# A change to a kernel

A Trainium2 kernel in raw Bass. Each change is traced through the code before it is run; then its result is given, and at the end why.

## The inputs

From the reference program:

~~~python
kernel_name = 'mk_decoder_postln_d1_seqx_r8_3f331e'
~~~

The reference program's inputs, by name, type and shape:

~~~text
x: float32 [4, 512, 128]
ctx_768: float32 [4, 77, 96]
L0_attn_w_x: float32 [128, 128]
L0_attn_b_x: float32 [128]
L0_attn_w_y: float32 [128, 128]
L0_attn_b_y: float32 [128]
L0_attn_conv_w: float32 [4, 128]
L0_attn_conv_b: float32 [128]
L0_attn_gi_w: float32 [128, 128]
L0_attn_gi_b: float32 [128]
L0_attn_ga_w: float32 [128, 128]
L0_attn_ga_b: float32 [128]
L0_attn_a_param: float32 [128]
L0_xattn_Wq: float32 [128, 128]
L0_xattn_bq: float32 [128]
L0_xattn_Wk: float32 [96, 128]
L0_xattn_bk: float32 [128]
L0_xattn_Wv: float32 [96, 128]
L0_xattn_bv: float32 [128]
L0_xattn_Wo: float32 [128, 128]
L0_xattn_bo: float32 [128]
L0_ffn_fc1_A: float32 [32, 128, 64]
L0_ffn_fc1_B: float32 [32, 64, 512]
L0_ffn_fc2_A: float32 [32, 512, 64]
L0_ffn_fc2_B: float32 [32, 64, 128]
L0_ffn_fc1_logits: float32 [32]
L0_ffn_fc2_logits: float32 [32]
~~~

## The kernel

This version passes the check below. Parts that the changes do not touch are left out, as marked.

~~~python
from contextlib import ExitStack
import numpy as np
import concourse.bass as bass
from concourse import mybir
ALU = mybir.AluOpType
ACT = mybir.ActivationFunctionType
F32 = mybir.dt.float32
F32R = mybir.dt.float32r
AX_X = mybir.AxisListType.X
P = 128
B, T, D = 4, 512, 128
TPB = T // P
NT = B * TPB
M, DC = 77, 96
H = 16
HD = D // H
HH = H // 2
HALF = HH * M
NG = H // 4
QUAD = 4 * M
RT = -(-HALF // P)
PADW = RT * P
VC = HD + 1
NP_, R, F = 32, 64, 512
KT = NP_ * R // P
FT = F // P
TW = 4
C_GATE = 8.0
CLAMP = 10000.0
SCALE = float(HD) ** -0.5
EPS = 1e-5
V_CW, V_BX, V_BY, V_CB, V_GIB, V_GAB, V_AP, V_BQ, V_BO, V_BQS = 0, 4, 5, 6, 7, 8, 9, 10, 11, 12
V_N = V_BQS + NG
W_X, W_Y, W_GI, W_GA, W_Q, W_O, W_QS = range(7)
W_N = W_QS + NG
def build(nc, xT, vecs, wpack, kvpack, logits, a1T, b1, a2T, b2, ident, hmask, vmask, out):
    with ExitStack() as ctx:
        def sb(name, shape, dt=F32):
            return ctx.enter_context(nc.sbuf_tensor(name, shape, dt))
        def sem(name):
            return ctx.enter_context(nc.semaphore(name))
# ... lines 42 to 49 left out
        x2n = aa[:].rearrange("p b (t d) -> p (b t) d", d=D)
        x2T = yy
# ... lines 52 to 54 left out
        idn = sb("idn", [P, P])
# ... lines 56 to 62 left out
        a1 = sb("a1", [P, KT, D])
# ... lines 64 to 66 left out
        w1 = sb("w1", [P, F])
        w2 = sb("w2", [P, FT, D])
# ... lines 69 to 78 left out
        oT = late[0:HH * VC, H * M + 4 * PADW:H * M + 4 * PADW + 2 * P]
        mx = sb("mx", [P, H])
        mc = sb("mc", [P, H])
        rden = sb("rden", [P, 2, H])
        st = sb("st", [P, 2, TPB, 6])
        mv = sb("mv", [P, 2, TPB, 2])
        ve = sb("ve", [P, 2, TPB])
        rs = sb("rs", [P, 2, TPB])
        nb = sb("nb", [P, 2, TPB])
        st3 = sb("st3", [P, TPB, 6])
        mv3 = sb("mv3", [P, TPB, 2])
        ve3 = sb("ve3", [P, TPB])
        rs3 = sb("rs3", [P, TPB])
        mhalf = sb("mhalf", [P, TPB])
        ot = a1[:, 0:2 * TPB].rearrange("p (s t) d -> p s t d", t=TPB)
        rr = a1[:, 2 * TPB:3 * TPB]
        on = a1[:, 3 * TPB:3 * TPB + 2]
        onT = a1[:, 3 * TPB + 2:4 * TPB]
        hT = b1s[:, 0:2 * FT].rearrange("p (s f) t -> p s f t", f=FT)
        ps = ctx.enter_context(nc.psum_tensor("ps", [P, 8, 512], F32))
        bank = [ps[:, i, :] for i in range(8)]
        flat = ps[:].rearrange("p a c -> p (a c)")
        SC = flat[:, 0:H * M]
        PT = flat[:, 3 * 512:3 * 512 + PADW]
        OB, MB, FB = bank[5], bank[6], bank[7]
        HC = HH * VC
        KPS = ps[:, 4:4 + NG - 1, :]
        AT, AN, TA = OB[0:HC, 0:2 * P], FB[:, 0:H * VC], FB[:, 256:256 + P]
        ld = {n: sem(f"ld_{n}") for n in ("vec", "x0", "x1", "x2", "x3", "w", "w2", "kv", "lg", "a1",
                                          "b1a", "b1b", "b2", "a2a", "a2b", "id", "hm", "vm")}
        s_const = sem("const_ready")
        s_abs = sem("abs_a_param")
        s_sp_e = sem("softplus_exp")
        s_sp_l = sem("softplus_ln")
        s_nsp = sem("neg_softplus_ready")
        s_lmax = sem("logit_max")
        s_lexp = sem("logit_exp")
        s_wsel = sem("primitive_weights")
# ... lines 117 to 163 left out
        s_pt = sem("turned_probs_ready")
        s_ot = sem("attention_channel_major")
        s_ots = sem("attention_in_sbuf")
        s_o = sem("attention_token_major")
        s_on = sem("attention_normed")
        s_ontps = sem("attention_turned")
        s_ont = sem("turned_attention_ready")
        s_rps = sem("r2_in_psum")
        s_var = sem("variance_ready")
        s_rstd = sem("rstd_ready")
        s_x2n = sem("ln2_ready")
        s_x2tps = sem("ln2_turned")
        s_x2t = sem("ln2_channel_major")
        s_hps = sem("hidden_in_psum")
        s_h = sem("hidden_ready")
        s_fps = sem("ffn_in_psum")
        s_r3 = sem("r3_ready")
        s_out = sem("output_ready")
        s_st = [sem(f"output_stored_{i}") for i in range(B)]
        s_var3 = sem("variance3_ready")
        s_rstd3 = sem("rstd3_ready")
        s_gin = sem("gated_input")
        s_pad = sem("probs_padding_zeroed")
        s_st2 = sem("ln2_statistics")
        s_dve = sem("vector_step")
        s_pool = sem("pool_step")
        block = ctx.enter_context(nc.Block())
        Q0_BANKS = (0, 1, 2, 6)
        Y_BANKS = (2, 3, 7, 1)
        @block.sync
        def _(sp):
            sp.dma_start(w[:, 0:2], wpack[:, 0:2]).then_inc(ld["w"], 16)
            sp.dma_start(xc[:, 0], xT[:, 0]).then_inc(ld["x0"], 16)
            sp.dma_start(vec[:], vecs).then_inc(ld["vec"], 16)
            sp.dma_start(lg[:], logits.partition_broadcast(P)).then_inc(ld["lg"], 16)
            for b in range(1, B):
                sp.dma_start(xc[:, b], xT[:, b]).then_inc(ld[f"x{b}"], 16)
            sp.dma_start(kvp[:], kvpack).then_inc(ld["kv"], 16)
            sp.dma_start(w[:, 2:], wpack[:, 2:]).then_inc(ld["w2"], 16)
            sp.dma_start(vm[:], vmask).then_inc(ld["vm"], 16)
            sp.dma_start(a1[:], a1T).then_inc(ld["a1"], 16)
            sp.dma_start(hm[:], hmask).then_inc(ld["hm"], 16)
            sp.dma_start(b1s[:, 0:KT // 2], b1[:, 0:KT // 2]).then_inc(ld["b1a"], 16)
            sp.dma_start(b2s[:], b2).then_inc(ld["b2"], 16)
            sp.dma_start(idn[:], ident).then_inc(ld["id"], 16)
            sp.dma_start(b1s[:, KT // 2:], b1[:, KT // 2:]).then_inc(ld["b1b"], 16)
            sp.dma_start(a2[:, 0:KT // 2], a2T[:, 0:KT // 2]).then_inc(ld["a2a"], 16)
            sp.dma_start(a2[:, KT // 2:], a2T[:, KT // 2:]).then_inc(ld["a2b"], 16)
            for b in range(1, B):
                sp.wait_ge(s_qh, b)
                sp.wait_ge(s_ql, b)
                if b >= 2:
                    sp.wait_ge(s_sps, TPB * (b - 1))
                for i, part in enumerate((qh, qh, ql, ql)):
                    for g in range(NG):
                        sp.dma_start(qs[32 * i:32 * i + 32, b % 2, g].bitcast(F32),
                                     part[32 * g:32 * g + 32, b].bitcast(F32)).then_inc(s_qs[b % 2], 16)
            for b in range(B):
                sp.wait_ge(s_out, b + 1)
                sp.dma_start(out[b].rearrange("(t p) d -> p t d", p=P), ot[:, b % 2]).then_inc(s_st[b], 16)
            for b in range(B):
                sp.wait_ge(s_st[b], 16)
        @block.tensor
        def _(pe):
            mm = nc.tensor.matmul
            def branch_x(b):
                pe.wait_ge(ld[f"x{b}"], 16)
                if b >= 2:
                    pe.wait_ge(s_x1, b - 1)
                mm(bank[b % 2], w[:, W_X], xc[:, b], start=True, stop=True).then_inc(s_x1ps, 1)
            def branch_y(b):
                if b == 3:
                    pe.wait_ge(s_x1, 4)
                mm(bank[Y_BANKS[b]], w[:, W_Y], xc[:, b], start=True, stop=True).then_inc(s_yps, 1)
            pe.wait_ge(ld["w"], 16)
            for b in range(2):
# ... lines 240 to 259 left out
            def gates(b):
                pe.wait_ge(s_x2, b + 1)
                if b == 0:
                    pe.wait_ge(ld["w2"], 16)
                    pe.wait_ge(s_x1, B)
                if b == 1:
                    pe.wait_ge(s_y, B)
                if b >= 2:
                    pe.wait_ge(s_gx, b - 1)
                mm(bank[b % 2], w[:, W_GI], x2[:, b], start=True, stop=True).then_inc(s_gxps, 1)
                if b == 0:
                    pe.wait_ge(s_y, 2)
                if b >= 2:
                    pe.wait_ge(s_ga, b - 1)
                mm(bank[2 + b % 2], w[:, W_GA], x2[:, b], start=True, stop=True).then_inc(s_gaps, 1)
            def values(b):
                if b == 0:
                    pe.wait_ge(s_kl, 1)
                if b >= 2:
                    pe.wait_ge(s_vhat, b - 1)
                for i in range(RT):
                    at = (i * P) % M
                    o = bank[5 + b % 2][:, i * D:(i + 1) * D] if i < RT - 1 else bank[4][:, b * D:(b + 1) * D]
                    last = mm(o, ctxr[:, b, at:at + P], wv, start=True, stop=True)
                last.then_inc(s_vps, 1)
            def compose_w1(lo, hi):
                for k in range(lo, hi):
                    if k == 0:
                        pe.wait_ge(s_a1w, 1)
                        pe.wait_ge(s_y, B)
                    if k % (KT // 2) == 0:
                        pe.wait_ge(ld["b1a" if k == 0 else "b1b"], 16)
                    last = mm(FB, a1[:, k], b1s[:, k], start=(k == 0), stop=(k == KT - 1))
                    if k == KT - 1:
                        last.then_inc(s_w1ps, 1)
            def compose_w2(lo, hi):
                for n in range(lo, hi):
                    j, k = divmod(n, KT)
                    if n == 0:
                        pe.wait_ge(s_w1, 1)
                        pe.wait_ge(s_b2w, 1)
                    if j == 0 and k % (KT // 2) == 0:
                        pe.wait_ge(ld["a2a" if k == 0 else "a2b"], 16)
                    last = mm(FB[:, j * D:(j + 1) * D], a2[:, k, j * P:(j + 1) * P], b2s[:, k],
                              start=(k == 0), stop=(k == KT - 1))
                    if n == FT * KT - 1:
                        last.then_inc(s_w2ps, 1)
# ... lines 307 to 319 left out
            def turn_ln1(b):
                pe.wait_ge(s_x1n, b + 1)
                if b == 0:
                    pe.wait_ge(s_vhat, B)
                if b >= 1:
                    pe.wait_ge(s_x1t, b)
                for i in range(TPB):
                    last = nc.tensor.transpose(OB[:, i * P:(i + 1) * P], x1n[:, b * TPB + i], idn[:])
                last.then_inc(s_x1tps, 1)
            def stack_q0():
                pe.wait_ge(s_x1t, 1)
                pe.wait_ge(s_gx, B)
                pe.wait_ge(s_ga, B)
                for g in range(NG):
                    mm(bank[Q0_BANKS[g]], w[:, W_QS + g], x2[:, 0], start=True, stop=True).then_inc(s_q0ps, 1)
            def project_q(b):
                pe.wait_ge(s_x1t, b + 1)
                if b == 1:
                    pe.wait_ge(s_q0l, NG)
                else:
                    pe.wait_ge(s_ql, b - 1)
                mm(MB, w[:, W_Q], x2[:, b], start=True, stop=True).then_inc(s_qps, 1)
            gates(0)
            gates(1)
# ... lines 344 to 358 left out
            def scores(t):
                b = t // TPB
                if t == 0:
                    pe.wait_ge(s_q0h, NG)
                    pe.wait_ge(s_q0l, NG)
                elif t % TPB == 0:
                    pe.wait_ge(s_qs[b % 2], 16 * 4 * NG * (2 if b == 3 else 1))
                if t % TPB == 0:
                    pe.wait_ge(s_ks, b + 1)
                if t >= 1:
                    pe.wait_ge(s_z, t)
                for g in range(NG):
                    lo = g * QUAD
                    while lo < (g + 1) * QUAD:
                        hi = min((g + 1) * QUAD, (lo // 512 + 1) * 512)
                        last = mm(SC[:, lo:hi], qs[:, b % 2, g, (t % TPB) * P:(t % TPB + 1) * P],
                                  ks[:, b, g, lo - g * QUAD:hi - g * QUAD], start=True, stop=True)
                        lo = hi
                last.then_inc(s_sps, 1)
            def turn_probs(t, f):
                n = 2 * t + f
                pe.wait_ge(s_p, n + 1)
                if n == 0:
                    pe.wait_ge(s_x1n, B)
                    pe.wait_ge(s_pad, 1)
                else:
                    pe.wait_ge(s_pt, n)
                for i in range(RT):
                    last = nc.tensor.transpose(PT[:, i * P:(i + 1) * P], pb[:, f, i * P:(i + 1) * P], idn[:])
                last.then_inc(s_ptps, 1)
            def weigh_values(t, f):
                pe.wait_ge(s_pt, 2 * t + f + 1)
                if t == 0 and f == 0:
                    pe.wait_ge(s_x1t, B)
                    pe.wait_ge(s_ones, 1)
                if t >= 1 and f == 0:
                    pe.wait_ge(s_ots, t)
                for i in range(RT):
                    last = mm(AT[:, f * P:(f + 1) * P], vhat[:, t // TPB, f, i].rearrange("p h c -> p (h c)"),
                              ptb[:, f, i * P:(i + 1) * P], start=(i == 0), stop=(i == RT - 1))
                last.then_inc(s_ot, 1)
            def turn_back(t):
                if t == 0:
                    pe.wait_ge(s_w2, 1)
                else:
                    pe.wait_ge(s_ont, t)
                pe.wait_ge(s_ots, t + 1)
                for f in range(2):
                    last = nc.tensor.transpose(AN[:, f * HC:(f + 1) * HC], oT[:, f * P:(f + 1) * P], idn[0:HC, 0:HC])
                last.then_inc(s_o, 1)
            def turn_attention(t):
                pe.wait_ge(s_on, t + 1)
                nc.tensor.transpose(TA, on[:, t % 2], idn[:]).then_inc(s_ontps, 1)
            def project(t):
                c = slice((t % TPB) * P, (t % TPB + 1) * P)
                pe.wait_ge(s_ont, t + 1)
                if t == 0:
                    pe.wait_ge(s_ql, B - 1)
                    pe.wait_ge(s_x1b, B)
                else:
                    pe.wait_ge(s_x2n, t)
                pe.wait_ge(s_ont, t + 1)
                mm(MB[:, 0:P], xc[:, t // TPB, c], idn[:], start=True, stop=False)
                mm(MB[:, 0:P], onT[:, t % 2], w[:, W_O], start=False, stop=True).then_inc(s_rps, 1)
            turn_r1(2)
            compose_w2(0, 8)
# ... lines 425 to 431 left out
            compose_w2(28, 34)
            project_q(2)
            scores(1)
            compose_w2(34, 46)
            turn_ln1(3)
            compose_w2(46, 54)
            project_q(3)
            turn_probs(0, 0)
            compose_w2(54, 64)
            for t in range(NT + 1):
                now, before = t < NT, t >= 1
                if t + 2 < NT:
                    scores(t + 2)
                if now:
                    turn_probs(t, 1)
                if before:
                    turn_attention(t - 1)
                if now:
                    weigh_values(t, 0)
                if before:
                    project(t - 1)
                if now:
                    weigh_values(t, 1)
                if t + 1 < NT:
                    turn_probs(t + 1, 0)
                if now:
                    turn_back(t)
            def ffn_turn(b):
                if b == 0:
                    pe.wait_ge(s_ont, NT)
                if b >= 1:
                    pe.wait_ge(s_x2t, b)
                pe.wait_ge(s_x2n, TPB * (b + 1))
                for i in range(TPB):
                    last = nc.tensor.transpose(FB[:, i * P:(i + 1) * P], x2n[:, b * TPB + i], idn[:])
                last.then_inc(s_x2tps, 1)
            def ffn_hidden(b, j):
                if j == 0:
                    pe.wait_ge(s_x2t, b + 1)
                if b == 0:
                    pe.wait_ge(s_pt, 2 * NT)
                    pe.wait_ge(s_z, NT)
                else:
                    pe.wait_ge(s_h, FT * (b - 1) + j + 1)
                mm(bank[j], w1[:, j * P:(j + 1) * P], x2T[:, b % 2], start=True, stop=True).then_inc(s_hps, 1)
            def ffn_out(b):
                o = bank[4 + b % 2]
                if b < 2:
                    pe.wait_ge(s_on, NT)
                    pe.wait_ge(s_ont, NT)
                else:
                    pe.wait_ge(s_r3, b - 1)
                pe.wait_ge(s_h, FT * (b + 1))
                for i in range(TPB):
                    for j in range(FT):
                        last = mm(o[:, i * P:(i + 1) * P], hT[:, b % 2, j, i * P:(i + 1) * P], w2[:, j],
                                  start=(j == 0), stop=(j == FT - 1))
                last.then_inc(s_fps, 1)
            ffn_turn(0)
            for j in range(FT):
                ffn_hidden(0, j)
            for b in range(B):
                if b + 1 < B:
                    ffn_turn(b + 1)
                    for j in range(FT):
                        ffn_hidden(b + 1, j)
                ffn_out(b)
        @block.scalar
        def _(act):
            def col(c):
                return vec[:, c:c + 1]
            fn = nc.scalar.activation
            act.wait_ge(s_abs, 1)
            fn(spt[:, 1:2], spt[:, 0:1], ACT.Exp, scale=-1.0).then_inc(s_sp_e, 1)
            act.wait_ge(s_lmax, 1)
            for i in range(2):
                last = fn(lg[:, i], lg[:, i], ACT.Exp, bias=lgm[:, i:i + 1], accum_out=lgs[:, i:i + 1])
            last.then_inc(s_lexp, 1)
            act.wait_ge(s_sp_e, 1)
            fn(spt[:, 2:3], spt[:, 1:2], ACT.Ln, bias=1.0).then_inc(s_sp_l, 1)
            act.wait_ge(s_const, 2)
            for b in range(B):
                act.wait_ge(s_x1ps, b + 1)
                fn(x1p[:, b, TW - 1:], bank[b % 2], ACT.Identity, bias=col(V_BX)).then_inc(s_x1, 1)
                act.wait_ge(s_x1, b + 1)
                fn(x2[:, b], x1p[:, b, 0:T], ACT.Identity, scale=col(V_CW), bias=col(V_CB)).then_inc(s_tap0, 1)
            for b in range(B):
                act.wait_ge(s_yps, b + 1)
                fn(yy[:, b], bank[Y_BANKS[b]], ACT.Gelu, bias=col(V_BY)).then_inc(s_y, 1)
            for b in range(B):
                act.wait_ge(s_gxps, b + 1)
                fn(gx[:, b], bank[b % 2], ACT.Sigmoid, bias=col(V_GIB)).then_inc(s_gx, 1)
                act.wait_ge(s_gaps, b + 1)
                fn(aa[:, b], bank[2 + b % 2], ACT.Sigmoid, bias=col(V_GAB)).then_inc(s_ga, 1)
            act.wait_ge(s_nsp, 1)
            def decay(b):
                act.wait_ge(s_u, b + 1)
                fn(aa[:, b], aa[:, b], ACT.Exp, scale=spt[:, 4:5]).then_inc(s_a, 1)
            for b in range(B):
                act.wait_ge(s_ga, b + 1)
                fn(uu[:, b], aa[:, b], ACT.Exp, scale=spt[:, 5:6]).then_inc(s_u, 1)
            decay(0)
            decay(1)
            for b in range(B):
                act.wait_ge(s_uc, b + 1)
                fn(uu[:, b], uu[:, b], ACT.Sqrt, scale=-1.0, bias=1.0).then_inc(s_mult, 1)
            decay(2)
            decay(3)
            def take_w1():
                act.wait_ge(s_w1ps, 1)
                nc.scalar.copy(w1[:], FB).then_inc(s_w1, 1)
            def take_w2():
                act.wait_ge(s_w2ps, 1)
                nc.scalar.copy(w2[:].rearrange("p j d -> p (j d)"), FB).then_inc(s_w2, 1)
            def ln1(b):
                act.wait_ge(s_rstd, b + 1)
                for i in range(TPB):
                    last = fn(x1n[:, b * TPB + i], bank[3 + b % 2][:, i * P:(i + 1) * P], ACT.Identity,
                              scale=rs[:, b % 2, i:i + 1], bias=nb[:, b % 2, i:i + 1])
                last.then_inc(s_x1n, 1)
            def take_ln1(b):
                act.wait_ge(s_x1tps, b + 1)
                nc.scalar.copy(x2[:, b], OB).then_inc(s_x1t, 1)
            def take_q0():
                for g in range(NG):
                    act.wait_ge(s_q0ps, g + 1)
                    fn(qs[:, 0, g], bank[Q0_BANKS[g]], ACT.Identity,
                       bias=col(V_BQS + g)).then_inc(s_q0h, 1)
            def take_q(b):
                act.wait_ge(s_qps, b)
                act.wait_ge(s_hy, b + 1)
                fn(qh[:, b], MB, ACT.Identity, bias=col(V_BQ)).then_inc(s_qh, 1)
            def cap(t):
                act.wait_ge(s_z, t + 1)
                z = zb[t % 2][:, HALF:2 * HALF]
                fn(z, z, ACT.Relu, scale=-1.0).then_inc(s_zn, 1)
            def probs(t, f):
                n = 2 * t + f
                act.wait_ge(s_zn if f else s_zc, t + 1)
                if n >= 2:
                    act.wait_ge(s_ptps, n - 1)
                fn(pb[:, f, 0:HALF], zb[t % 2][:, f * HALF:(f + 1) * HALF], ACT.Exp,
                   scale=-1.0 if f else 1.0).then_inc(s_p, 1)
            def take_probs(t, f):
                n = 2 * t + f
                act.wait_ge(s_ptps, n + 1)
                if n >= 2:
                    act.wait_ge(s_ot, n - 1)
                nc.scalar.copy(ptb[:, f], PT).then_inc(s_pt, 1)
            def take_attention(t):
                act.wait_ge(s_ontps, t + 1)
                nc.scalar.copy(onT[:, t % 2], TA).then_inc(s_ont, 1)
            def take_out(t):
                act.wait_ge(s_ot, 2 * (t + 1))
                if t >= 1:
                    act.wait_ge(s_o, t)
                nc.scalar.copy(oT, AT).then_inc(s_ots, 1)
            def ln2(t):
                act.wait_ge(s_rstd, B + t + 1)
                fn(x2n[:, t], MB[:, 0:P], ACT.Identity, scale=rs[:, t % 2, 0:1],
                   bias=nb[:, t % 2, 0:1]).then_inc(s_x2n, 1)
            ln1(0)
            take_ln1(0)
            take_w1()
            take_q0()
            for b in range(1, 3):
                ln1(b)
# ... lines 599 to 601 left out
            probs(0, 0)
            ln1(3)
            take_ln1(3)
            probs(0, 1)
            take_q(3)
            take_probs(0, 0)
            cap(1)
            probs(1, 0)
            take_w2()
            for t in range(NT + 2):
                now = t < NT
                if now:
                    take_probs(t, 1)
                if 1 <= t <= NT:
                    take_attention(t - 1)
                if t >= 2:
                    ln2(t - 2)
                if t + 1 < NT:
                    probs(t + 1, 1)
                if now:
                    take_out(t)
                if t + 1 < NT:
                    take_probs(t + 1, 0)
                if t + 2 < NT:
                    cap(t + 2)
                    probs(t + 2, 0)
            for b in range(B):
                act.wait_ge(s_x2tps, b + 1)
                if b >= 2:
                    act.wait_ge(s_hps, FT * (b - 1))
                nc.scalar.copy(x2T[:, b % 2], FB).then_inc(s_x2t, 1)
                if b >= 2:
                    act.wait_ge(s_fps, b - 1)
                for j in range(FT):
                    act.wait_ge(s_hps, FT * b + j + 1)
                    fn(hT[:, b % 2, j], bank[j], ACT.Gelu_apprx_tanh).then_inc(s_h, 1)
        @block.vector
        def _(dve):
            steps = [0]
            def step(ins):
                steps[0] += 1
                ins.then_inc(s_dve, 1)
                dve.wait_ge(s_dve, steps[0])
            v = nc.vector
            v.memset(mhalf[:], -0.5).then_inc(s_const, 1)
            dve.wait_ge(ld["vec"], 16)
            step(v.tensor_scalar(spt[:, 6:7], vec[:, V_AP:V_AP + 1], -1.0, None, ALU.mult))
            v.tensor_tensor(spt[:, 0:1], spt[:, 6:7], vec[:, V_AP:V_AP + 1], ALU.max).then_inc(s_abs, 1)
            dve.wait_ge(ld["lg"], 16)
            step(v.tensor_reduce(lgm[:], lg[:], AX_X, ALU.max))
            v.tensor_scalar(lgm[:], lgm[:], -1.0, None, ALU.mult).then_inc(s_lmax, 1)
            dve.wait_ge(s_lexp, 1)
            step(v.reciprocal(lgs[:], lgs[:]))
# ... lines 655 to 663 left out
            step(v.tensor_scalar(spt[:, 4:5], spt[:, 3:4], -C_GATE, None, ALU.mult))
            v.tensor_scalar(spt[:, 5:6], spt[:, 3:4], -2.0 * C_GATE, None, ALU.mult).then_inc(s_nsp, 1)
            def v_heads(b):
                dve.wait_ge(s_vps, b + 1)
                for f in range(2):
                    last = v.tensor_tensor(
                        vhat[:, b, f, 0:RT - 1, :, 0:HD],
                        bank[5 + b % 2].rearrange("p (i f h c) -> p f i h c", i=RT - 1, f=2, h=HH)[:, f],
                        vm[:, 0:RT - 1].unsqueeze(3).to_broadcast([P, RT - 1, HH, HD]), ALU.mult)
                last.then_inc(s_vhat, 1)
            def v_heads_last():
                for f in range(2):
                    last = v.tensor_tensor(
                        vhat[:, :, f, RT - 1, :, 0:HD],
                        bank[4].rearrange("p (b f h c) -> p f b h c", b=B, f=2, h=HH)[:, f],
                        vm[:, RT - 1].unsqueeze(1).unsqueeze(3).to_broadcast([P, B, HH, HD]), ALU.mult)
                last.then_inc(s_vhat, 1)
            for b in range(B):
                dve.wait_ge(s_tap0, b + 1)
                for i in range(1, TW):
                    ins = v.scalar_tensor_tensor(x2[:, b], x1p[:, b, i:i + T], vec[:, V_CW + i:V_CW + i + 1],
                                                 x2[:, b], ALU.mult, ALU.add)
                    if i < TW - 1:
                        step(ins)
                ins.then_inc(s_x2, 1)
            dve.wait_ge(s_kps, 1)
            def of_k(q):
                return ((KPS[q, :, 0:B * M], kst[q, 0:NG - 1]),
                        (KPS[q, 0:2, B * M:B * M + 2 * M],
                         kst[q, NG - 1].rearrange("p (i m) -> p i m", i=2)))
            for src, dst in of_k(slice(0, P)):
                ins = v.tensor_scalar(dst, src, SCALE, None, ALU.mult)
            ins.then_inc(s_kh, 1)
            dve.wait_ge(s_kh, 1)
            for i in (1, 3):
                for src, dst in of_k(slice(32 * i, 32 * i + 32)):
                    ins = v.scalar_tensor_tensor(dst, src, SCALE, dst.bitcast(F32), ALU.mult, ALU.subtract)
            ins.then_inc(s_kl, 1)
            def cap_u(b):
                dve.wait_ge(s_u, b + 1)
                v.tensor_scalar(uu[:, b], uu[:, b], 1.0, None, ALU.min).then_inc(s_uc, 1)
# ... lines 705 to 714 left out
            def recur(b):
                dve.wait_ge(s_mult, b + 1)
                dve.wait_ge(s_gin, b + 1)
                step(v.tensor_tensor(gx[:, b, 1:], gx[:, b, 1:], uu[:, b, 1:], ALU.mult))
                dve.wait_ge(s_a, b + 1)
                step(v.tensor_tensor_scan(uu[:, b], aa[:, b], gx[:, b], 0.0, ALU.mult, ALU.add))
                dve.wait_ge(s_y, b + 1)
                v.tensor_tensor(yy[:, b], yy[:, b], uu[:, b], ALU.mult).then_inc(s_hy, 1)
            def stats(src, slot, n):
                for i in range(n):
                    ins = v.bn_stats(st[:, slot, i], src(i))
                step(ins)
                for i in range(n):
                    ins = v.bn_aggr(mv[:, slot, i], st[:, slot, i])
                ins.then_inc(s_var, 1)
            def ln1_stats(b):
                dve.wait_ge(s_r1ps, b + 1)
                if b >= 2:
                    dve.wait_ge(s_x1n, b - 1)
                stats(lambda i: bank[3 + b % 2][:, i * P:(i + 1) * P], b % 2, TPB)
            def q0_low():
                hi = slice(P // 2, P)
                for g in range(NG):
                    dve.wait_ge(s_q0h, g + 1)
                    v.scalar_tensor_tensor(qs[hi, 0, g], bank[Q0_BANKS[g]][hi], vec[hi, V_BQS + g:V_BQS + g + 1],
                                           qs[hi, 0, g].bitcast(F32), ALU.add, ALU.subtract).then_inc(s_q0l, 1)
            def q_low(b):
                dve.wait_ge(s_qh, b)
                v.scalar_tensor_tensor(ql[:, b], MB, vec[:, V_BQ:V_BQ + 1], qh[:, b].bitcast(F32), ALU.add,
                                       ALU.subtract).then_inc(s_ql, 1)
            def top_score(t):
                dve.wait_ge(s_sps, t + 1)
                step(v.tensor_reduce(mx[:], SC.rearrange("p (h m) -> p h m", m=M), AX_X, ALU.max))
                step(v.tensor_scalar(mc[:], mx[:], CLAMP, -CLAMP, ALU.min, ALU.max))
            def shift_scores(t):
                if t >= 2:
                    dve.wait_ge(s_p, 2 * (t - 1))
                v.scalar_tensor_tensor(zb[t % 2].rearrange("p (h m) -> p h m", m=M),
                                       SC.rearrange("p (h m) -> p h m", m=M), -CLAMP,
                                       mc[:].unsqueeze(2).to_broadcast([P, H, M]),
                                       ALU.max, ALU.subtract).then_inc(s_z, 1)
                dve.wait_ge(s_z, t + 1)
                v.tensor_scalar(zb[t % 2][:, 0:HALF], zb[t % 2][:, 0:HALF], 0.0, None, ALU.min).then_inc(s_zc, 1)
            def norm_heads(t):
                dve.wait_ge(s_o, t + 1)
                if t >= 2:
                    dve.wait_ge(s_ontps, t - 1)
                o = AN.rearrange("p (h c) -> p h c", c=VC)
                step(v.reciprocal(rden[:, t % 2], o[:, :, HD]))
                v.tensor_tensor(on[:, t % 2].rearrange("p (h c) -> p h c", c=HD), o[:, :, 0:HD],
                                rden[:, t % 2].unsqueeze(2).to_broadcast([P, H, HD]), ALU.mult).then_inc(s_on, 1)
            def ln2_stats(t):
                dve.wait_ge(s_rps, t + 1)
                if t < 2:
                    dve.wait_ge(s_x1n, B)
                v.bn_stats(st[:, t % 2, 0], MB[:, 0:P]).then_inc(s_st2, 1)
            def ln2_mean(t):
                dve.wait_ge(s_st2, t + 1)
                if t >= 2:
                    dve.wait_ge(s_rstd, B + t - 1)
                v.bn_aggr(mv[:, t % 2, 0], st[:, t % 2, 0]).then_inc(s_var, 1)
            recur(0)
            recur(1)
# ... lines 778 to 790 left out
            q_low(3)
            for t in range(NT + 1):
                if t + 2 < NT:
                    top_score(t + 2)
                    shift_scores(t + 2)
                if t >= 1:
                    ln2_stats(t - 1)
                    ln2_mean(t - 1)
                if t < NT:
                    norm_heads(t)
            for b in range(B):
                dve.wait_ge(s_fps, b + 1)
                if b >= 1:
                    dve.wait_ge(s_out, b)
                v.tensor_tensor(rr.rearrange("p t d -> p (t d)"), bank[4 + b % 2],
                                x2n[:, b * TPB:(b + 1) * TPB].rearrange("p t d -> p (t d)"),
                                ALU.add).then_inc(s_r3, 1)
                dve.wait_ge(s_r3, b + 1)
                for i in range(TPB):
                    ins = v.bn_stats(st3[:, i], rr[:, i])
                step(ins)
                for i in range(TPB):
                    ins = v.bn_aggr(mv3[:, i], st3[:, i])
                ins.then_inc(s_var3, 1)
                dve.wait_ge(s_rstd3, b + 1)
                if b >= 2:
                    dve.wait_ge(s_st[b - 2], 16)
                for i in range(TPB):
                    ins = v.tensor_scalar(ot[:, b % 2, i], rr[:, i], mv3[:, i, 0:1], rs3[:, i:i + 1],
                                          ALU.subtract, ALU.mult)
                ins.then_inc(s_out, 1)
        @block.gpsimd
        def _(pool):
            g = nc.gpsimd
            g.memset(x1p[:, :, 0:TW - 1], 0.0).then_inc(s_const, 1)
            pool.wait_ge(ld["vm"], 16)
            g.tensor_copy(vhat[:].rearrange("p b f i h c -> p (b f) (i h) c")[:, :, :, HD],
                          vm[:].rearrange("p i h -> p (i h)").unsqueeze(1).to_broadcast([P, 2 * B, RT * HH])
                          ).then_inc(s_ones, 1)
            pool.wait_ge(s_wsel, 1)
            pool.wait_ge(ld["a1"], 16)
            g.tensor_tensor(a1[:], a1[:], wsel[:, 0, :].unsqueeze(2).to_broadcast([P, KT, D]),
                            ALU.mult).then_inc(s_a1w, 1)
            pool.wait_ge(ld["b2"], 16)
            g.tensor_tensor(b2s[:], b2s[:], wsel[:, 1, :].unsqueeze(2).to_broadcast([P, KT, D]),
                            ALU.mult).then_inc(s_b2w, 1)
            def gate_input(b):
                pool.wait_ge(s_gx, b + 1)
                g.tensor_tensor(gx[:, b], gx[:, b], x2[:, b], ALU.mult).then_inc(s_gin, 1)
            def add_x(b):
                pool.wait_ge(s_hy, b + 1)
                g.tensor_tensor(xc[:, b], xc[:, b], yy[:, b], ALU.add).then_inc(s_r1, 1)
            def add_bo(b):
                pool.wait_ge(s_x1t, b + 1)
                g.tensor_tensor(xc[:, b], x2[:, b], vec[:, V_BO:V_BO + 1].to_broadcast([P, T]),
                                ALU.add).then_inc(s_x1b, 1)
            def part_heads(b):
                if b == 0:
                    pool.wait_ge(s_kl, 1)
                    pool.wait_ge(ld["hm"], 16)
                for gr in range(NG):
                    last = g.tensor_tensor(ks[:, b, gr].rearrange("p (h m) -> p h m", m=M),
                                           kst[:, gr, b * M:(b + 1) * M].bitcast(F32).unsqueeze(1).to_broadcast([P, 4, M]),
                                           hm[:].unsqueeze(2).to_broadcast([P, 4, M]), ALU.mult)
                last.then_inc(s_ks, 1)
            steps = [0]
            def step(ins):
                steps[0] += 1
                ins.then_inc(s_pool, 1)
                pool.wait_ge(s_pool, steps[0])
            def root(n, slot, width):
                pool.wait_ge(s_var, n + 1)
                step(g.tensor_scalar(ve[:, slot, 0:width], mv[:, slot, 0:width, 1], EPS, 1.0, ALU.add, ALU.mult))
                step(g.tensor_tensor(rs[:, slot, 0:width], ve[:, slot, 0:width], mhalf[:, 0:width], ALU.pow))
                step(g.tensor_tensor(ve[:, slot, 0:width], mv[:, slot, 0:width, 0], rs[:, slot, 0:width], ALU.mult))
                g.tensor_scalar(nb[:, slot, 0:width], ve[:, slot, 0:width], 0.0, -1.0, ALU.add,
                                ALU.mult).then_inc(s_rstd, 1)
            def root3(b):
                pool.wait_ge(s_var3, b + 1)
                step(g.tensor_scalar(ve3[:], mv3[:, :, 1], EPS, 1.0, ALU.add, ALU.mult))
                g.tensor_tensor(rs3[:], ve3[:], mhalf[:], ALU.pow).then_inc(s_rstd3, 1)
            for b in range(B):
                gate_input(b)
            part_heads(0)
            pool.wait_ge(s_const, 2)
            add_x(0)
            add_x(1)
            root(0, 0, TPB)
            add_x(2)
            root(1, 1, TPB)
            add_x(3)
            root(2, 0, TPB)
            root(3, 1, TPB)
            pool.wait_ge(s_w1ps, 1)
            g.memset(pb[:, :, HALF:PADW], 0.0).then_inc(s_pad, 1)
            part_heads(1)
            for b in range(B):
                add_bo(b)
            part_heads(2)
            part_heads(3)
            for t in range(NT):
                root(B + t, t % 2, 1)
            for b in range(B):
                root3(b)
def kernel(x, ctx_768, L0_attn_w_x, L0_attn_b_x, L0_attn_w_y, L0_attn_b_y, L0_attn_conv_w, L0_attn_conv_b,
           L0_attn_gi_w, L0_attn_gi_b, L0_attn_ga_w, L0_attn_ga_b, L0_attn_a_param, L0_xattn_Wq, L0_xattn_bq,
           L0_xattn_Wk, L0_xattn_bk, L0_xattn_Wv, L0_xattn_bv, L0_xattn_Wo, L0_xattn_bo, L0_ffn_fc1_A,
           L0_ffn_fc1_B, L0_ffn_fc2_A, L0_ffn_fc2_B, L0_ffn_fc1_logits, L0_ffn_fc2_logits):
    import concourse.bacc as bacc
    from concourse.bass_utils import run_bass_kernel_spmd
    c = np.ascontiguousarray
    a = {}
    a["xT"] = c(np.transpose(x, (2, 0, 1)))
    a["vecs"] = c(np.stack([*L0_attn_conv_w, L0_attn_b_x, L0_attn_b_y, L0_attn_conv_b, L0_attn_gi_b,
                            L0_attn_ga_b, L0_attn_a_param, L0_xattn_bq, L0_xattn_bo,
                            *np.tile(L0_xattn_bq.reshape(NG, D // NG), (1, 4))], axis=1))
    a["wpack"] = c(np.stack([L0_attn_w_x, L0_attn_w_y, L0_attn_gi_w, L0_attn_ga_w, L0_xattn_Wq, L0_xattn_Wo,
                             *(np.tile(L0_xattn_Wq[:, i:i + 32], (1, 4)) for i in range(0, D, 32))], axis=1))
    ctxT = np.transpose(ctx_768, (2, 0, 1))
    ctxT = np.concatenate([ctxT, ctxT, ctxT], axis=2).reshape(DC, B * 3 * M)
    ctxT = np.concatenate([ctxT, np.ones((1, B * 3 * M), np.float32)], axis=0)
    wk = np.concatenate([L0_xattn_Wk, L0_xattn_bk[None]], axis=0)
    wkv = np.concatenate([*(np.tile(wk[:, i:i + 32], (1, 4)) for i in range(0, D, 32)),
                          np.concatenate([L0_xattn_Wv, L0_xattn_bv[None]], axis=0)], axis=1)
    a["kvpack"] = c(np.concatenate([ctxT, wkv], axis=1))
    a["logits"] = c(np.stack([L0_ffn_fc1_logits, L0_ffn_fc2_logits]))
    a["a1T"] = c(np.transpose(np.transpose(L0_ffn_fc1_A, (0, 2, 1)).reshape(KT, P, D), (1, 0, 2)))
    a["b1"] = c(np.transpose(L0_ffn_fc1_B.reshape(KT, P, F), (1, 0, 2)))
    a["a2T"] = c(np.transpose(np.transpose(L0_ffn_fc2_A, (0, 2, 1)).reshape(KT, P, F), (1, 0, 2)))
    a["b2"] = c(np.transpose(L0_ffn_fc2_B.reshape(KT, P, D), (1, 0, 2)))
    a["ident"] = np.eye(P, dtype=np.float32)
    a["hmask"] = c(np.tile(np.repeat(np.eye(4, dtype=np.float32), HD, axis=0), (4, 1)))
    row = np.arange(PADW)
    a["vmask"] = c(np.transpose((row[:, None] // M == np.arange(HH)[None]).astype(np.float32).reshape(RT, P, HH),
                                (1, 0, 2)))
    nc = bacc.Bacc("TRN2", target_bir_lowering=False, num_devices=1)
    names = ["xT", "vecs", "wpack", "kvpack", "logits", "a1T", "b1", "a2T", "b2", "ident", "hmask", "vmask"]
    arrays = {f"in_{n}": a[n] for n in names}
    args = [nc.dram_tensor(f"in_{n}", a[n].shape, F32, kind="ExternalInput").ap() for n in names]
    out = nc.dram_tensor("out", (B, T, D), F32, kind="ExternalOutput").ap()
    build(nc, *args, out)
    r = run_bass_kernel_spmd(nc, [arrays], core_ids=[0])
    return r.results[0]["out"]
~~~

## The check

Each version is built for the chip and then run in the instruction-level simulator with its race detector on. The run must end, and the outputs must be finite and agree with the reference within bounds. A version can fail by a data race, a semaphore race, a deadlock, NaN or inf, wrong values, a read of memory that it has not written, or a refusal by the build. The simulator fills memory that was never written with NaN and refuses most reads of bytes that still belong to an earlier tile.

## Change 1, to the kernel above

~~~diff
--- before.py
+++ after.py
@@ -24,6 +24,9 @@
 NP_, R, F = 32, 64, 512
 KT = NP_ * R // P
 FT = F // P
+UT = TPB // 2
+NU = NT // UT
+OT_N = 4
 TW = 4
 C_GATE = 8.0
 CLAMP = 10000.0
@@ -85,13 +88,13 @@
         ve = sb("ve", [P, 2, TPB])
         rs = sb("rs", [P, 2, TPB])
         nb = sb("nb", [P, 2, TPB])
-        st3 = sb("st3", [P, TPB, 6])
-        mv3 = sb("mv3", [P, TPB, 2])
-        ve3 = sb("ve3", [P, TPB])
-        rs3 = sb("rs3", [P, TPB])
+        st3 = sb("st3", [P, 2, UT, 6])
+        mv3 = sb("mv3", [P, 2, UT, 2])
+        ve3 = sb("ve3", [P, 2, UT])
+        rs3 = sb("rs3", [P, 2, UT])
         mhalf = sb("mhalf", [P, TPB])
-        ot = a1[:, 0:2 * TPB].rearrange("p (s t) d -> p s t d", t=TPB)
-        rr = a1[:, 2 * TPB:3 * TPB]
+        ot = a1[:, 0:OT_N * UT].rearrange("p (s t) d -> p s t d", t=UT)
+        rr = a1[:, OT_N * UT:(OT_N + 2) * UT].rearrange("p (s t) d -> p s t d", t=UT)
         on = a1[:, 3 * TPB:3 * TPB + 2]
         onT = a1[:, 3 * TPB + 2:4 * TPB]
         hT = b1s[:, 0:2 * FT].rearrange("p (s f) t -> p s f t", f=FT)
@@ -104,6 +107,7 @@
         HC = HH * VC
         KPS = ps[:, 4:4 + NG - 1, :]
         AT, AN, TA = OB[0:HC, 0:2 * P], FB[:, 0:H * VC], FB[:, 256:256 + P]
+        TX = FB[:, 256 + P:]
         ld = {n: sem(f"ld_{n}") for n in ("vec", "x0", "x1", "x2", "x3", "w", "w2", "kv", "lg", "a1",
                                           "b1a", "b1b", "b2", "a2a", "a2b", "id", "hm", "vm")}
         s_const = sem("const_ready")
@@ -179,7 +183,7 @@
         s_fps = sem("ffn_in_psum")
         s_r3 = sem("r3_ready")
         s_out = sem("output_ready")
-        s_st = [sem(f"output_stored_{i}") for i in range(B)]
+        s_st = [sem(f"output_stored_{i}") for i in range(OT_N)]
         s_var3 = sem("variance3_ready")
         s_rstd3 = sem("rstd3_ready")
         s_gin = sem("gated_input")
@@ -218,11 +222,13 @@
                     for g in range(NG):
                         sp.dma_start(qs[32 * i:32 * i + 32, b % 2, g].bitcast(F32),
                                      part[32 * g:32 * g + 32, b].bitcast(F32)).then_inc(s_qs[b % 2], 16)
-            for b in range(B):
-                sp.wait_ge(s_out, b + 1)
-                sp.dma_start(out[b].rearrange("(t p) d -> p t d", p=P), ot[:, b % 2]).then_inc(s_st[b], 16)
-            for b in range(B):
-                sp.wait_ge(s_st[b], 16)
+            for u in range(NU):
+                b, i = divmod(u * UT, TPB)
+                sp.wait_ge(s_out, u + 1)
+                sp.dma_start(out[b, i * P:(i + UT) * P].rearrange("(t p) d -> p t d", p=P),
+                             ot[:, u % OT_N]).then_inc(s_st[u % OT_N], 16)
+            for i in range(OT_N):
+                sp.wait_ge(s_st[i], 16 * (NU // OT_N))
         @block.tensor
         def _(pe):
             mm = nc.tensor.matmul
@@ -402,6 +408,8 @@
                     pe.wait_ge(s_w2, 1)
                 else:
                     pe.wait_ge(s_ont, t)
+                if t >= 3:
+                    pe.wait_ge(s_x2t, t - 2)
                 pe.wait_ge(s_ots, t + 1)
                 for f in range(2):
                     last = nc.tensor.transpose(AN[:, f * HC:(f + 1) * HC], oT[:, f * P:(f + 1) * P], idn[0:HC, 0:HC])
@@ -409,6 +417,11 @@
             def turn_attention(t):
                 pe.wait_ge(s_on, t + 1)
                 nc.tensor.transpose(TA, on[:, t % 2], idn[:]).then_inc(s_ontps, 1)
+            def turn_ln2(t):
+                pe.wait_ge(s_x2n, t + 1)
+                if t >= 1:
+                    pe.wait_ge(s_x2t, t)
+                nc.tensor.transpose(TX, x2n[:, t], idn[:]).then_inc(s_x2tps, 1)
             def project(t):
                 c = slice((t % TPB) * P, (t % TPB + 1) * P)
                 pe.wait_ge(s_ont, t + 1)
@@ -438,7 +451,7 @@
             project_q(3)
             turn_probs(0, 0)
             compose_w2(54, 64)
-            for t in range(NT + 1):
+            for t in range(NT):
                 now, before = t < NT, t >= 1
                 if t + 2 < NT:
                     scores(t + 2)
@@ -446,56 +459,60 @@
                     turn_probs(t, 1)
                 if before:
                     turn_attention(t - 1)
+                if t >= 3:
+                    turn_ln2(t - 3)
                 if now:
                     weigh_values(t, 0)
+                if now:
+                    weigh_values(t, 1)
                 if before:
                     project(t - 1)
-                if now:
-                    weigh_values(t, 1)
                 if t + 1 < NT:
                     turn_probs(t + 1, 0)
                 if now:
                     turn_back(t)
-            def ffn_turn(b):
-                if b == 0:
-                    pe.wait_ge(s_ont, NT)
-                if b >= 1:
-                    pe.wait_ge(s_x2t, b)
-                pe.wait_ge(s_x2n, TPB * (b + 1))
-                for i in range(TPB):
-                    last = nc.tensor.transpose(FB[:, i * P:(i + 1) * P], x2n[:, b * TPB + i], idn[:])
-                last.then_inc(s_x2tps, 1)
             def ffn_hidden(b, j):
-                if j == 0:
-                    pe.wait_ge(s_x2t, b + 1)
+                pe.wait_ge(s_x2t, TPB * (b + 1))
                 if b == 0:
                     pe.wait_ge(s_pt, 2 * NT)
                     pe.wait_ge(s_z, NT)
                 else:
                     pe.wait_ge(s_h, FT * (b - 1) + j + 1)
-                mm(bank[j], w1[:, j * P:(j + 1) * P], x2T[:, b % 2], start=True, stop=True).then_inc(s_hps, 1)
-            def ffn_out(b):
-                o = bank[4 + b % 2]
-                if b < 2:
-                    pe.wait_ge(s_on, NT)
-                    pe.wait_ge(s_ont, NT)
+                mm(bank[j], w1[:, j * P:(j + 1) * P], x2T[:, b], start=True, stop=True).then_inc(s_hps, 1)
+            def ffn_out(u):
+                b, first = divmod(u * UT, TPB)
+                if u == 0:
+                    pe.wait_ge(s_pt, 2 * NT)
+                elif u == 1:
+                    pe.wait_ge(s_ots, NT)
+                elif u == 2:
+                    pe.wait_ge(s_x2n, NT)
+                elif u == 3:
+                    pe.wait_ge(s_x2t, NT)
                 else:
-                    pe.wait_ge(s_r3, b - 1)
+                    pe.wait_ge(s_r3, u - 3)
                 pe.wait_ge(s_h, FT * (b + 1))
-                for i in range(TPB):
+                for i in range(UT):
                     for j in range(FT):
-                        last = mm(o[:, i * P:(i + 1) * P], hT[:, b % 2, j, i * P:(i + 1) * P], w2[:, j],
+                        last = mm(bank[4 + u % 4][:, i * P:(i + 1) * P],
+                                  hT[:, b % 2, j, (first + i) * P:(first + i + 1) * P], w2[:, j],
                                   start=(j == 0), stop=(j == FT - 1))
                 last.then_inc(s_fps, 1)
-            ffn_turn(0)
-            for j in range(FT):
-                ffn_hidden(0, j)
-            for b in range(B):
-                if b + 1 < B:
-                    ffn_turn(b + 1)
+            turn_attention(NT - 1)
+            turn_ln2(NT - 3)
+            ffn_hidden(0, 0)
+            project(NT - 1)
+            ffn_hidden(0, 1)
+            turn_ln2(NT - 2)
+            ffn_hidden(0, 2)
+            ffn_hidden(0, 3)
+            turn_ln2(NT - 1)
+            for b in range(1, B + 1):
+                if b < B:
                     for j in range(FT):
-                        ffn_hidden(b + 1, j)
-                ffn_out(b)
+                        ffn_hidden(b, j)
+                for u in range(NU // B * (b - 1), NU // B * b):
+                    ffn_out(u)
         @block.scalar
         def _(act):
             def col(c):
@@ -586,6 +603,9 @@
                 if t >= 1:
                     act.wait_ge(s_o, t)
                 nc.scalar.copy(oT, AT).then_inc(s_ots, 1)
+            def take_ln2(t):
+                act.wait_ge(s_x2tps, t + 1)
+                nc.scalar.copy(x2T[:, t // TPB, (t % TPB) * P:(t % TPB + 1) * P], TX).then_inc(s_x2t, 1)
             def ln2(t):
                 act.wait_ge(s_rstd, B + t + 1)
                 fn(x2n[:, t], MB[:, 0:P], ACT.Identity, scale=rs[:, t % 2, 0:1],
@@ -608,12 +628,14 @@
             cap(1)
             probs(1, 0)
             take_w2()
-            for t in range(NT + 2):
+            for t in range(NT):
                 now = t < NT
                 if now:
                     take_probs(t, 1)
-                if 1 <= t <= NT:
+                if t >= 1:
                     take_attention(t - 1)
+                if t >= 3:
+                    take_ln2(t - 3)
                 if t >= 2:
                     ln2(t - 2)
                 if t + 1 < NT:
@@ -625,16 +647,24 @@
                 if t + 2 < NT:
                     cap(t + 2)
                     probs(t + 2, 0)
-            for b in range(B):
-                act.wait_ge(s_x2tps, b + 1)
+            def hidden(b, j):
+                act.wait_ge(s_hps, FT * b + j + 1)
                 if b >= 2:
-                    act.wait_ge(s_hps, FT * (b - 1))
-                nc.scalar.copy(x2T[:, b % 2], FB).then_inc(s_x2t, 1)
-                if b >= 2:
-                    act.wait_ge(s_fps, b - 1)
+                    act.wait_ge(s_fps, NU // B * (b - 1))
+                fn(hT[:, b % 2, j], bank[j], ACT.Gelu_apprx_tanh).then_inc(s_h, 1)
+            take_attention(NT - 1)
+            take_ln2(NT - 3)
+            ln2(NT - 2)
+            hidden(0, 0)
+            hidden(0, 1)
+            take_ln2(NT - 2)
+            ln2(NT - 1)
+            hidden(0, 2)
+            hidden(0, 3)
+            take_ln2(NT - 1)
+            for b in range(1, B):
                 for j in range(FT):
-                    act.wait_ge(s_hps, FT * b + j + 1)
-                    fn(hT[:, b % 2, j], bank[j], ACT.Gelu_apprx_tanh).then_inc(s_h, 1)
+                    hidden(b, j)
         @block.vector
         def _(dve):
             steps = [0]
@@ -798,27 +828,35 @@
                     ln2_mean(t - 1)
                 if t < NT:
                     norm_heads(t)
-            for b in range(B):
-                dve.wait_ge(s_fps, b + 1)
-                if b >= 1:
-                    dve.wait_ge(s_out, b)
-                v.tensor_tensor(rr.rearrange("p t d -> p (t d)"), bank[4 + b % 2],
-                                x2n[:, b * TPB:(b + 1) * TPB].rearrange("p t d -> p (t d)"),
+            def add_ffn(u):
+                dve.wait_ge(s_fps, u + 1)
+                if u >= 2:
+                    dve.wait_ge(s_out, u - 1)
+                v.tensor_tensor(rr[:, u % 2].rearrange("p t d -> p (t d)"), bank[4 + u % 4][:, 0:UT * P],
+                                x2n[:, u * UT:(u + 1) * UT].rearrange("p t d -> p (t d)"),
                                 ALU.add).then_inc(s_r3, 1)
-                dve.wait_ge(s_r3, b + 1)
-                for i in range(TPB):
-                    ins = v.bn_stats(st3[:, i], rr[:, i])
+            def ln3_stats(u):
+                dve.wait_ge(s_r3, u + 1)
+                for i in range(UT):
+                    ins = v.bn_stats(st3[:, u % 2, i], rr[:, u % 2, i])
                 step(ins)
-                for i in range(TPB):
-                    ins = v.bn_aggr(mv3[:, i], st3[:, i])
+                for i in range(UT):
+                    ins = v.bn_aggr(mv3[:, u % 2, i], st3[:, u % 2, i])
                 ins.then_inc(s_var3, 1)
-                dve.wait_ge(s_rstd3, b + 1)
-                if b >= 2:
-                    dve.wait_ge(s_st[b - 2], 16)
-                for i in range(TPB):
-                    ins = v.tensor_scalar(ot[:, b % 2, i], rr[:, i], mv3[:, i, 0:1], rs3[:, i:i + 1],
-                                          ALU.subtract, ALU.mult)
+            def ln3(u):
+                dve.wait_ge(s_rstd3, u + 1)
+                if u >= OT_N:
+                    dve.wait_ge(s_st[u % OT_N], 16 * (u // OT_N))
+                for i in range(UT):
+                    ins = v.tensor_scalar(ot[:, u % OT_N, i], rr[:, u % 2, i], mv3[:, u % 2, i, 0:1],
+                                          rs3[:, u % 2, i:i + 1], ALU.subtract, ALU.mult)
                 ins.then_inc(s_out, 1)
+            for u in range(NU + 1):
+                if u < NU:
+                    add_ffn(u)
+                    ln3_stats(u)
+                if u >= 1:
+                    ln3(u - 1)
         @block.gpsimd
         def _(pool):
             g = nc.gpsimd
@@ -865,10 +903,10 @@
                 step(g.tensor_tensor(ve[:, slot, 0:width], mv[:, slot, 0:width, 0], rs[:, slot, 0:width], ALU.mult))
                 g.tensor_scalar(nb[:, slot, 0:width], ve[:, slot, 0:width], 0.0, -1.0, ALU.add,
                                 ALU.mult).then_inc(s_rstd, 1)
-            def root3(b):
-                pool.wait_ge(s_var3, b + 1)
-                step(g.tensor_scalar(ve3[:], mv3[:, :, 1], EPS, 1.0, ALU.add, ALU.mult))
-                g.tensor_tensor(rs3[:], ve3[:], mhalf[:], ALU.pow).then_inc(s_rstd3, 1)
+            def root3(u):
+                pool.wait_ge(s_var3, u + 1)
+                step(g.tensor_scalar(ve3[:, u % 2], mv3[:, u % 2, :, 1], EPS, 1.0, ALU.add, ALU.mult))
+                g.tensor_tensor(rs3[:, u % 2], ve3[:, u % 2], mhalf[:, 0:UT], ALU.pow).then_inc(s_rstd3, 1)
             for b in range(B):
                 gate_input(b)
             part_heads(0)
@@ -890,8 +928,8 @@
             part_heads(3)
             for t in range(NT):
                 root(B + t, t % 2, 1)
-            for b in range(B):
-                root3(b)
+            for u in range(NU):
+                root3(u)
 def kernel(x, ctx_768, L0_attn_w_x, L0_attn_b_x, L0_attn_w_y, L0_attn_b_y, L0_attn_conv_w, L0_attn_conv_b,
            L0_attn_gi_w, L0_attn_gi_b, L0_attn_ga_w, L0_attn_ga_b, L0_attn_a_param, L0_xattn_Wq, L0_xattn_bq,
            L0_xattn_Wk, L0_xattn_bk, L0_xattn_Wv, L0_xattn_bv, L0_xattn_Wo, L0_xattn_bo, L0_ffn_fc1_A,
~~~

### Trace

1. Hunks in order.
- Constants: UT=2, NU=8, OT_N=4 (TPB=4, NT=16).
- `st3`, `mv3`, `ve3`, `rs3` get two slots of UT. `ot` is four slots in a1 blocks 0..7, `rr` two slots in blocks 8..11.
- `TX = FB[:, 384:512]`, in bank 7.
- `s_st` becomes OT_N semaphores, and the sync stores run per u.
- `turn_back` gains a wait on `s_x2t`. `turn_ln2` is new.
- The tensor loop ends at NT and calls `turn_ln2(t - 3)`. `project` moves behind `weigh_values(t, 1)`.
- `ffn_turn` is gone; `ffn_hidden` and `ffn_out` have new waits, and `ffn_out` new banks; the tail is new.
- Scalar: `take_ln2`, a shorter loop, `hidden`, a tail.
- Vector: `add_ffn`, `ln3_stats`, `ln3`, staggered. Pool: `root3` per u.

2. Aliases in a1. `ot` takes blocks 0..7, `rr` 8..11, `on` 12..13, `onT` 14..15. They are disjoint, and the last trip u=7 uses ot slot 3 (blocks 6..7) and rr slot 1 (blocks 10..11). `compose_w1`, a reader of a1, ends before `s_w1ps`, on which `take_w1` waits. Likely sound.

3. Stores. For u=3, divmod(6,4) gives b=1, i=2, so rows 256..511. For u=7, b=3, i=2. Each `s_st` slot takes two DMAs. `ln3(4)` waits for `s_st[0]` at 16 before writing slot 0, and store 4 waits for `s_out` 5, so the two DMAs of one semaphore are never in flight together. The final wait is 16*2=32. Closed.

4. Layernorm slots. `add_ffn(u)` waits for `s_out` u-1, so `ln3(u-2)` has finished with rr and mv3 of that slot. `ln3(u-2)` waited for `s_rstd3` u-1, so Pool has finished with ve3 and mv3 too. At u=2 the wait is `s_out` 1, and the vector loop has issued ln3(0) in trip u=1. At u=NU only `ln3(7)` runs. No cycle, no overwrite.

5. FFN banks. u=0 uses bank 4, the tail of PT (flat 1536..2175); `s_pt` 32 says ACT has read it. u=1 uses bank 5 behind `s_ots` 16; u=2 uses bank 6 behind `s_x2n` 16, which follows the statistics through `s_rstd`; u=3 uses bank 7 behind `s_x2t` 16. u=4 waits for `s_r3` 1, so `add_ffn(0)` has read bank 4. `ffn_hidden(0, j)` uses banks 0..3 behind `s_pt` 32 and `s_z` 16. `hidden(2, j)` overwrites hT slot 0 behind `s_fps` 2, which covers ffn_out(0) and (1). Each holds.

6. x2T. `take_ln2(t)` writes yy block t//4, columns (t%4)*128. `ffn_hidden(b)` waits for `s_x2t` 4(b+1), which covers all four. Readers of yy (`add_x`) finished before r1, hence long before x2n. Fine.

7. Does the reordered loop deadlock? Take t=3 on the tensor queue: turn_attention(2), turn_ln2(0) needing `s_x2n` 1, weigh(3,0), weigh(3,1), project(2), turn_probs(4,0), turn_back(3) needing `s_x2t` 1. ACT gives `s_x2n` 1 in its trip 2 by `ln2(0)`, whose project(0) was issued in tensor trip 1. `take_ln2(0)` in ACT trip 3 needs only turn_ln2(0). project(2) needs `s_x2n` 2, from `ln2(1)` in ACT trip 3, ahead of take_out(3). No cycle.
Tail: turn_ln2(13) needs `s_x2n` 14 (ACT trip 15) and `s_x2t` 13. project(15) needs `s_x2n` 15, from `ln2(14)` after take_ln2(13). turn_ln2(14) follows, then ACT runs hidden(0,0), hidden(0,1), take_ln2(14), ln2(15), which has project(15). turn_ln2(15) needs `s_x2n` 16. Every wait is met.

8. Bank 7 in the loop. It now holds AN (columns 0..143), TA (256..383) and TX (384..511), all of it used by TensorE, ACT and DVE. The Trainium skill's PSUM page says two engines on one bank and quadrant collide even at disjoint columns, reads included, so each pair needs an order.
- turn_back(t) against take_attention(t-1): `pe.wait_ge(s_ont, t)`. Closed.
- turn_back(t) against take_ln2(t-3): `pe.wait_ge(s_x2t, t - 2)`. Closed.
- turn_attention(t) against norm_heads(t): `s_on` t+1. Closed.
- norm_heads(t) on DVE against ACT's reads: turn_back(t) precedes it and had both waits. Closed.

9. turn_ln2 against take_attention, trip t=3. Tensor queue: `nc.tensor.transpose(TA, on[:, t % 2], idn[:]).then_inc(s_ontps, 1)` for t=2, raising `s_ontps` to 3, then at once `turn_ln2(0)`. That waits only for `s_x2n` 1, and writes TX. ACT, on `s_ontps` 3, runs `nc.scalar.copy(onT[:, t % 2], TA)` for t=2, reading bank 7 on all 128 partitions.
Is there an order? `s_x2n` 1 comes from ACT's trip 2, while take_attention(2) is in ACT's trip 3. So that wait says nothing about it. ACT's increment for the copy is `s_ont` 3; turn_ln2 does not wait for it, and the first tensor wait on it is in `project(2)`, behind weigh_values.

10. A middle trip, t=8: turn_attention(7), then turn_ln2(5) waits for `s_x2n` 6 and `s_x2t` 5. These come from ln2(5) and take_ln2(4), both in ACT trip 7. take_attention(7) is in ACT trip 8. Again unordered. Tail: turn_attention(15), turn_ln2(13) with `s_x2n` 14 and `s_x2t` 13, both from ACT trip 15 or before, while take_attention(15) comes after the loop. The same gap. turn_ln2(14) and (15) come behind project(15), which waits for `s_ont` 16, so those are ordered.

11. Could timing keep them apart? TX's transpose stands directly behind TA's, so its write falls about where ACT, released by `s_ontps`, begins to read TA. Nothing forces one first. The columns differ, so the values may survive an address-only view, but the bank is shared.

12. Weighing. Stores, slots, FFN banks, counts and progress hold. The one fault is TensorE writing TX in bank 7 while ACT may read TA in the same bank, first at t=3, in every trip to 15 and once in the tail. The forecast is a data race by PSUM bank conflict; the remaining doubt is whether the schedule simulated brings the two together.

Verdict before the run: it fails with a data race (chance of passing: 20 in 100).

### Result

The version failed with a data race.

~~~text
PsumBankConflict: PSUM bank conflict (core 0): Activation READ(ps) and the earlier PE WRITE(ps) both use PSUM bank 7, partitions 0-31, and nothing orders them: the earlier instruction is PE instruction #280 and engine Activation is only synchronized with PE instructions through #279.
Prior Instruction I-539 :  PE Matmult wait:S[ln2_ready]>=1 out=[dt.float32@ps_set+3968:[[4096, 128], [1, 128]]] in=[dt.float32@idn_set:[[128, 128], [1, 128]], dt.float32@aa_set:[[2048, 128], [1, 128]]] start_tensor_calc=True stop_tensor_calc=True is_transpose=True tile_size=(128, 128) tile_position=(0, 0)  update:S[ln2_turned]++1
Current Instruction I-1485 : ACT TensorCopy wait:S[attention_turned]>=3 out=[dt.float32@a1_set+1792:[[2048, 128], [1, 128]]] in=[dt.float32@ps_set+3840:[[4096, 128], [1, 128]]]  update:S[turned_attention_ready]++1
~~~

## Trying a fix

Step 9 found this. PE #280, which waits for `ln2_ready` 1, is `turn_ln2(0)` writing `TX`; the Activation copy waiting for `attention_turned` 3 is `take_attention(2)` reading `TA`. Both use bank 7. The repair supplies `s_ont` t+3 inside `turn_ln2`, capped at NT for the tail.

~~~diff
--- before.py
+++ after.py
@@ -419,4 +419,5 @@
                 nc.tensor.transpose(TA, on[:, t % 2], idn[:]).then_inc(s_ontps, 1)
             def turn_ln2(t):
+                pe.wait_ge(s_ont, min(t + 3, NT))
                 pe.wait_ge(s_x2n, t + 1)
                 if t >= 1:
~~~

In trip t, `turn_ln2(t - 3)` now waits for `s_ont` t, given by `take_attention(t - 1)`, which needs only transposes queued earlier. The tail's call 13 waits for 16, and calls 14 and 15 stay capped there. No wait cycle appears. The opposite direction is covered by `turn_back` and the queue. The main doubt is a hidden overlap in the left-out buffer declarations, because `x2T` now uses all four blocks of `yy`. Chance of passing: 88 in 100.

The patched version passed the check.

The pass confirms that the order is supplied and no wait cycle closes; on a chip the patched version was not run. It cures the fault and gives up the overlap of `turn_ln2` with the copy of `TA`. The forecast's "needs only transposes queued earlier" is false: that copy stands behind `take_probs(t, 1)`, whose `s_ot` 2t comes from `weigh_values(t - 1, 1)`, a matmul; it too is queued earlier, so the conclusion that no cycle closes stands. Its doubt about left-out buffer declarations was a guess, which the pass does not bear out.

## Why change 1 failed

The Trainium skill's PSUM page gives the rule: two engines may not use one bank and quadrant at once, even at disjoint columns. Before the change, the next transpose into bank 7 stood in `turn_back(t)`, behind `pe.wait_ge(s_ont, t)`.

On a chip the same page says colliding reads mostly return wrong data and `PSUM_COLLISION` is raised, so a run where the two overlap would be harmed (not run).

The trace in hindsight. The forecast of a data race was right. Step 9 decided it, and step 10 carries it rightly through the later trips and the tail, exempting `turn_ln2(14)` and `turn_ln2(15)`. The result settles the doubt of steps 11 and 12: the message gives a missing order ("nothing orders them") as its ground and speaks of no overlap in time. No second fault was named. The passing run of the patched version agrees with steps 3 to 8.

To carry over. When a new transpose is put into a PSUM bank that already holds another engine's operand, check it against every access that another engine makes to that bank in the same quadrants, and first against the read released by the instruction just ahead of it: disjoint columns do not separate them, and a wait on that engine's earlier work does not order its next read.
